# A change to a kernel

A Trainium2 kernel in Tile for eight cores. Each change is traced through the code before it is run; then its result is given, and at the end why.

## The inputs

From the reference program:

~~~python
kernel_name = 'mk_adaln_d1_jaxref_r8_cde214'
_drawn_inputs = setup_float32
def setup_float32(seed: int=0):
    np.random.seed(seed)
    _w = jnp.asarray
    def _L0_attn_setup():
        import math
        import jax, jax.numpy as jnp
        import numpy as np
        N_HEADS = 16
        D_EMBED = 128
        key = jax.random.key(0)
        ks = jax.random.split(key, 5)
        b, l, d = (2, 256, D_EMBED)
        return {'x': jax.random.normal(ks[0], (b, l, d), dtype=jnp.float32), 'w_in': jax.random.normal(ks[1], (3 * d, d), dtype=jnp.float32) * 0.02, 'b_in': jax.random.normal(ks[2], (3 * d,), dtype=jnp.float32) * 0.02, 'w_out': jax.random.normal(ks[3], (d, d), dtype=jnp.float32) * 0.02, 'b_out': jax.random.normal(ks[4], (d,), dtype=jnp.float32) * 0.02}
    _L0_attn_in = _L0_attn_setup()
    def _L0_ffn_setup():
        import jax, jax.numpy as jnp
        import numpy as np
        B, S, D, E, F = (2, 256, 128, 14, 256)
        key = jax.random.key(0)
        k = jax.random.split(key, 4)
        h = jax.random.normal(k[0], (B, S, D), dtype=jnp.float32)
        router_w = jax.random.normal(k[1], (D, E), dtype=jnp.float32) * 0.02
        w1 = jax.random.uniform(k[2], (E, D, F), dtype=jnp.float32, minval=-1.0, maxval=1.0) * float(np.sqrt(6.0 / D))
        w2 = jax.random.uniform(k[3], (E, F, D), dtype=jnp.float32, minval=-1.0, maxval=1.0) * float(np.sqrt(6.0 / F))
        b1 = jnp.zeros((E, F), dtype=jnp.float32)
        b2 = jnp.zeros((E, D), dtype=jnp.float32)
        return {'h': h, 'router_w': router_w, 'w1': w1, 'b1': b1, 'w2': w2, 'b2': b2}
    _L0_ffn_in = _L0_ffn_setup()
    _L0_c = _w((lambda *s: np.random.randn(*s).astype(np.float32) * 0.05)(32, 128))
    _L0_wmod = _w((lambda *s: np.random.randn(*s).astype(np.float32) * 0.05)(128, 6 * 128) * 128 ** (-0.5))
    _d = {'L0_attn_x': _L0_attn_in['x'], 'L0_attn_w_in': _L0_attn_in['w_in'], 'L0_attn_b_in': _L0_attn_in['b_in'], 'L0_attn_w_out': _L0_attn_in['w_out'], 'L0_attn_b_out': _L0_attn_in['b_out'], 'L0_ffn_router_w': _L0_ffn_in['router_w'], 'L0_ffn_w1': _L0_ffn_in['w1'], 'L0_ffn_b1': _L0_ffn_in['b1'], 'L0_ffn_w2': _L0_ffn_in['w2'], 'L0_ffn_b2': _L0_ffn_in['b2'], 'L0_c': _L0_c, 'L0_wmod': _L0_wmod}
    _x0 = _d['L0_attn_x']
    _d['L0_attn_x'] = jax.random.normal(jax.random.fold_in(jax.random.key(0), 1), (32, 256, 128), dtype=_x0.dtype)
    del _x0
    return _d
def setup_float32(seed=0):
    import zlib
    import numpy as np
    out = dict(_drawn_inputs(seed))
    spreads = {'L0_ffn_b1': (0.0, 2.0), 'L0_ffn_b2': (0.0, 2.0)}
    factors = {'L0_attn_w_in': 4.175, 'L0_attn_b_in': 8.0, 'L0_attn_w_out': 4.152, 'L0_attn_b_out': 8.0}
    for name, (base, spread) in spreads.items():
        noise = np.random.default_rng([zlib.crc32(name.encode()), seed]).standard_normal(out[name].shape)
        drawn = base * np.exp(spread * noise) if base else spread * noise
        out[name] = jnp.asarray(drawn.astype(out[name].dtype))
    for name, factor in factors.items():
        out[name] = (out[name] * factor).astype(out[name].dtype)
    return out
def setup_inputs():
    return {k: jnp.asarray(v).astype(jnp.bfloat16) for k, v in setup_float32(0).items()}
~~~

## The kernel

This version passes the check below.

~~~python
from concourse import bass, mybir
F32 = mybir.dt.float32
BF16 = mybir.dt.bfloat16
FP16 = mybir.dt.float16
I32 = mybir.dt.int32
ALU = mybir.AluOpType
ACT = mybir.ActivationFunctionType
AX = mybir.AxisListType
ET = mybir.EngineType
NB = 4
E = 14
CAP = 48
S = E * CAP
KP = 112
KT = S // KP
W2 = 2 * CAP
CH = [(0, 5), (5, 10), (10, 14)]
MISS = 8192.0
ROUNDS = -(-256 // CAP)
PLAN = """
0V 2V 1V W W W 6P W 18A 5P W W 7P W 4P W W 8P 13P 73V 64T 3A 14P 17A 70V 65T 77V 72V 66T 71V 9P 76V 74V 30T 75V
19V 20V 11P 67V 15P 32T 16P 78A 21V 12P 31A 140V 131T 79V 23T 139V 22T 144V 33T 80V 133T 10P 143V 27V 81P 83A
84V 119T W 24V 34V W 134A 82P 25V 28V 91T 137V 35T 48P 26V 138V 92A 87T 41P 37V W 40V 36V 88A 42P 50T 141V 142V
38V 43P 44T 29V 145A 39V 68T 55V 135T 45A 49P 53V 69T 146V 46T 56V 54V 93T 147V 57V 89T 47A 51T 148P 97V 107A
58T 95V 85T 106A 149P 86T 96V 98V 59A 52A 132T 99V 150P 100V 136T 102V 101V 154T 60V 151P 103A 186T 90T 155A 94T
152T 104V 153T 112V 105V 158T 113V 110P 109A 157T 156T 114V 61T W 159A 108P 115V W 162V W 116V 173A 111P 163V
160T 117V 161T 167V W 166V 174A 118V 164V 120T 165V 121T W 122V W 168V W 169V 123V W 62V W 170A 204V W W 206V
205T 210V 207T 171V 212V 211T 179V 63A 172V 209A 124V 213T 180V 175P 178V 198T 181V 208A 176P 215V W W 177P 214A
W 182V 238T 183V 192A 199A 184V 222T 193P 185V 239A 194V 187T 219P 236T 223A 189V 218V 229T 190V 237A 216V 224T
125A 263V 230A 265V 264T 217P 257V 225A 266T 259V 258T 191V 126V 195V 127V 260T 196V 200T 220P 128V 262A 261V
231T 268A 129V 240T 197V 130V 267A 226T 241V 221P 232A 242V 289T 227V 201A 284T 228V 290A 282T 273V 285A 274V
270P 291T 271V 283A 233T 292A 286T 235V 269P 275T 234V 288V 250T 276A 287V 243T 252V 277T 251V 272P 244V 293T
245V 278A 188T 246T 295V 279T 294V 202V 247T 203V 280V 253T X 249V 248V 255V 296T 281V 254T 297A 298V 303T 256V
299T 304A 305V 300T 306T 302V 307T 301V 309V 308V
"""
BANKS = [
    3, 2, 3, 4, 3, 3, 6, 4, 4, 3, 6, 0, 1, 2, 6, 4, 6, 2, 5, 0, 6, 4, 4, 3, 1, 3, 0, 6, 2, 0, 5, 0, 0, 5, 5, 2, 3,
    3, 5, 4, 3, 3, 5, 5, 5, 6, 3, 1, 1, 2, 2, 2, 3, 2, 1, 1, 5, 1, 1, 2, 2,
]
def input_shard_spec():
    cores = ("core_a", "core_b", "hbm")
    return {"L0_attn_x": (cores, None, None), "L0_c": (cores, None)}
def kernel(tc, ins, outs):
    nc = tc.nc
    V, A, P, T = nc.vector, nc.scalar, nc.gpsimd, nc.tensor
    out = outs[0]
    x_d, c_d, wmod_d = ins["L0_attn_x"], ins["L0_c"], ins["L0_wmod"]
    w_in_d, b_in_d = ins["L0_attn_w_in"], ins["L0_attn_b_in"]
    w_out_d, b_out_d = ins["L0_attn_w_out"], ins["L0_attn_b_out"]
    rw_d, w1_d, b1_d = ins["L0_ffn_router_w"], ins["L0_ffn_w1"], ins["L0_ffn_b1"]
    w2_d, b2_d = ins["L0_ffn_w2"], ins["L0_ffn_b2"]
    with (
        tc.sbuf_pool(name="const", bufs=1) as cp,
        tc.psum_pool(name="banks", bufs=1) as pp,
    ):
        phys = [pp.tile([128, 512], F32, name=f"bank{i}") for i in range(8)]
        made = [0]
        def bank(dt=F32):
            p = phys[BANKS[made[0]] if made[0] < len(BANKS) else made[0] % 7]
            made[0] += 1
            return p[:] if dt == F32 else p[:].bitcast(dt)
        def sb(shape, dt, name):
            return cp.tile(shape, dt, name=name)
        ops = []
        def op(**variants):
            ops.append(variants)
        ct = sb([128, NB], BF16, "ct")
        x_sb = sb([128, NB, 256], BF16, "x_sb")
        wmod = sb([128, 768], BF16, "wmod")
        wout = sb([128, 128], BF16, "wout")
        win = sb([128, 3, 128], BF16, "win")
        binc = sb([128, 3], BF16, "binc")
        bout = sb([128, 1], BF16, "bout")
        rw = sb([128, E], BF16, "rw")
        w1 = sb([128, E, 128, 2], BF16, "w1")
        w2 = sb([128, E, 2, 128], BF16, "w2")
        b1 = sb([128, 256], BF16, "b1")
        b2 = sb([E, 128], BF16, "b2")
        def load_x(h):
            nc.sync.dma_start(
                out=x_sb[:, 2 * h : 2 * h + 2, :].rearrange("p b (j d) -> p b j d", j=2),
                in_=x_d[2 * h : 2 * h + 2].rearrange("b (p j) d -> p b j d", j=2),
            )
        nc.sync.dma_start(out=ct[:], in_=c_d[:, :].rearrange("b d -> d b"))
        load_x(0)
        nc.sync.dma_start(out=wmod[:], in_=wmod_d[:, :])
        nc.sync.dma_start(out=wout[:], in_=w_out_d[:, :])
        nc.sync.dma_start(out=win[:], in_=w_in_d[:, :].rearrange("(k p) d -> p k d", p=128))
        load_x(1)
        nc.sync.dma_start(out=binc[:], in_=b_in_d[:].rearrange("(k p) -> p k", p=128))
        nc.sync.dma_start(out=bout[:], in_=b_out_d[:].rearrange("(p o) -> p o", o=1))
        nc.sync.dma_start(out=rw[:], in_=rw_d[:, :])
        V.memset(b1[:], 0.0)
        nc.sync.dma_start(out=b1[0:E], in_=b1_d[:, :])
        nc.sync.dma_start(out=b2[:], in_=b2_d[:, :])
        for lo, hi in CH:
            nc.sync.dma_start(
                out=w1[:, lo:hi].rearrange("d e f i -> d e (f i)"), in_=w1_d[lo:hi].rearrange("e d f -> d e f"))
            nc.sync.dma_start(
                out=w2[:, lo:hi].rearrange("f e i d -> f e (i d)"),
                in_=w2_d[lo:hi].rearrange("e (f i) d -> f e (i d)", i=2))
        ones = sb([128, 128], BF16, "ones")
        onesf = sb([128, 128], F32, "onesf")
        eps = sb([128, 1], F32, "eps")
        warm = sb([128, 3], F32, "warm")
        ident = sb([128, 128], BF16, "ident")
        identf = sb([128, 128], F32, "identf")
        identh = sb([128, 128], FP16, "identh")
        cen = sb([128, 128], F32, "cen")
        pick = sb([128, 3, 16, 8], BF16, "pick")
        rwf = sb([128, E], F32, "rwf")
        desc = sb([128, E], F32, "desc")
        base = sb([1, E], BF16, "base")
        upper = sb([128, 128], BF16, "upper")
        iota_s = sb([128, S], FP16, "iota_s")
        iota_p = sb([128, KT], F32, "iota_p")
        op(V=lambda: V.memset(ones[:], 1.0))
        op(V=lambda: V.memset(onesf[:], 1.0))
        op(V=lambda: V.memset(eps[:], 1e-5))
        op(A=lambda: A.activation(warm[:, 0:1], onesf[:, 0:1], ACT.Tanh))
        def diagonal(t, src):
            return P.affine_select(t[:], src[:], [[1, 128]], ALU.is_equal, 0.0, base=0, channel_multiplier=-1)
        op(P=lambda: diagonal(ident, ones))
        for k in range(3):
            op(P=lambda k=k: P.affine_select(
                pick[:, k], ones[:].rearrange("p (h i) -> p h i", h=16),
                [[24, 16], [1, 8]], ALU.is_equal, 0.0, base=16 - 128 * k, channel_multiplier=-1))
        op(P=lambda: diagonal(identf, onesf))
        op(P=lambda: P.tensor_scalar(cen[:], identf[:], -1.0 / 128, None, ALU.add))
        op(P=lambda: P.tensor_copy(rwf[:], rw[:]))
        def iota(t, step, n, first, chan):
            return P.iota(t[:], [[step, n]], base=first, channel_multiplier=chan, allow_small_or_imprecise_dtypes=True)
        op(P=lambda: iota(desc, -1, E, E, 0))
        op(P=lambda: iota(base, CAP, E, 0, 0))
        op(P=lambda: P.affine_select(upper[:], ones[:], [[1, 128]], ALU.is_gt, 0.0, base=0, channel_multiplier=-1))
        op(P=lambda: iota(iota_s, 1, S, 0, 0))
        op(P=lambda: iota(iota_p, KP, KT, 0, 1))
        op(P=lambda: P.tensor_copy(identh[:], identf[:]))
        SA, CA1, SB, CB1 = range(4)
        th = sb([128, NB], F32, "th")
        hilo = sb([128, 2, NB], BF16, "hilo")
        sc = sb([128, NB], F32, "sc")
        op(A=lambda: A.activation(th[:], ct[:], ACT.Tanh, scale=0.5))
        op(A=lambda: A.activation(warm[:, 1:2], onesf[:, 0:1], ACT.Sqrt))
        op(V=lambda: V.scalar_tensor_tensor(hilo[:, 0, :], th[:], 1.0, ct[:], ALU.add, ALU.mult))
        op(V=lambda: V.scalar_tensor_tensor(sc[:], th[:], 1.0, ct[:], ALU.add, ALU.mult))
        op(V=lambda: V.tensor_tensor(hilo[:, 1, :], sc[:], hilo[:, 0, :], ALU.subtract))
        pm = [bank(), bank()]
        def mod_matmul(n, blk):
            o = pm[n > 1][:, n * NB : (n + 1) * NB]
            lhs = wmod[:, blk * 128 : (blk + 1) * 128]
            return [T.matmul(o, lhs, hilo[:, i, :], start=(i == 0), stop=(i == 1)) for i in range(2)]
        op(T=lambda: mod_matmul(0, 2) + mod_matmul(1, 5))
        op(T=lambda: mod_matmul(2, 0) + mod_matmul(3, 1) + mod_matmul(4, 3) + mod_matmul(5, 4))
        g2 = pm[0][:, 0 : 2 * NB]
        sgn = sb([128, 2 * NB], F32, "sgn")
        mag = sb([128, 2 * NB], F32, "mag")
        hg = sb([128, 2 * NB], F32, "hg")
        gb = sb([128, NB], F32, "gb")
        mod = sb([128, 4, NB], F32, "mod")
        op(V=lambda: V.tensor_scalar(sgn[:], g2, 0.0, 0.5, ALU.is_ge, ALU.subtract))
        op(V=lambda: V.tensor_tensor(mag[:], g2, sgn[:], ALU.mult))
        op(V=lambda: V.scalar_tensor_tensor(hg[:], mag[:], 0.25, sgn[:], ALU.max, ALU.mult))
        op(V=lambda: V.tensor_scalar(mod[:].rearrange("p k b -> p (k b)"), pm[1][:, 2 * NB : 6 * NB], 0.5, None,
                                     ALU.mult))
        op(V=lambda: V.tensor_scalar(mod[:, 1:4:2], mod[:, 1:4:2], 1.0, None, ALU.add))
        op(V=lambda: V.tensor_scalar(gb[:], hg[:, NB : 2 * NB], 2.0, None, ALU.mult))
        wot = sb([128, 128], BF16, "wot")
        wv = sb([128, 129], BF16, "wv")
        gmat = sb([128, 128], BF16, "gmat")
        kcol = sb([128, 1], F32, "kcol")
        kcolb = sb([128, 1], BF16, "kcolb")
        kcoll = sb([128, 1], BF16, "kcoll")
        diag = sb([128, NB, 128], BF16, "diag")
        wb = sb([128, NB, 128], BF16, "wb")
        pwt, pv, pgg = bank(BF16), bank(), bank()
        def copy(dst, src):
            op(A=lambda: A.copy(dst, src), V=lambda: V.tensor_copy(dst, src))
        def both(fn):
            op(V=lambda: fn(V), P=lambda: fn(P))
        def affine(dst, src, scale, bias):
            op(A=lambda: A.activation(dst, src, ACT.Identity, bias=bias, scale=scale),
               V=lambda: V.tensor_scalar(dst, src, scale, bias, ALU.mult, ALU.add))
        def affine3(dst, src, scale, bias):
            op(A=lambda: A.activation(dst, src, ACT.Identity, bias=bias, scale=scale),
               V=lambda: V.tensor_scalar(dst, src, scale, bias, ALU.mult, ALU.add),
               P=lambda: P.tensor_scalar(dst, src, scale, bias, ALU.mult, ALU.add))
        op(T=lambda: [T.transpose(pwt[:, 0:128], wout[:], ident[:])])
        copy(wot[:], pwt[:, 0:128])
        op(T=lambda: [T.matmul(pv[:, 0:128], pick[:, k].rearrange("p h i -> p (h i)"), win[:, k, :],
                               start=(k == 0), stop=False) for k in range(3)])
        op(T=lambda: [T.matmul(pv[:, 128:129], pick[:, k].rearrange("p h i -> p (h i)"), binc[:, k : k + 1],
                               start=False, stop=(k == 2)) for k in range(3)])
        copy(wv[:], pv[:, 0:129])
        op(T=lambda: [T.matmul(pgg[:, 0:129], wot[:], wv[:], start=True, stop=True)])
        copy(gmat[:], pgg[:, 0:128])
        op(V=lambda: V.tensor_tensor(kcol[:], pgg[:, 128:129], bout[:], ALU.add))
        op(V=lambda: V.tensor_copy(kcolb[:], kcol[:]))
        op(V=lambda: V.tensor_tensor(kcoll[:], kcol[:], kcolb[:], ALU.subtract))
        for b in range(NB):
            both(lambda e, b=b: e.tensor_scalar(diag[:, b], ident[:], hg[:, b : b + 1], 2.0, ALU.mult, ALU.mult))
        for h in range(2):
            pe = bank()
            op(T=lambda h=h, pe=pe: [T.matmul(
                pe[:, 0:256], gmat[:], diag[:, 2 * h : 2 * h + 2].rearrange("p b d -> p (b d)"),
                start=True, stop=True)])
            copy(wb[:, 2 * h : 2 * h + 2].rearrange("p b d -> p (b d)"), pe[:, 0:256])
        rwb = sb([128, 2, NB, E], F32, "rwb")
        rwt = sb([128, NB, E], F32, "rwt")
        gr = sb([128, NB, E], F32, "gr")
        rc2, gr2, wr2 = (sb([128, 2, NB, E], BF16, n) for n in ("rc2", "gr2", "wr2"))
        for k, row in enumerate((CB1, SB)):
            both(lambda e, k=k, row=row: e.tensor_tensor(
                rwb[:, k], rwf[:].unsqueeze(1).broadcast_to([128, NB, E]),
                mod[:, row].unsqueeze(2).broadcast_to([128, NB, E]), ALU.mult))
        prw, prt, pwr = bank()[:, 0 : NB * E], bank()[:, 0 : NB * E], bank()[:, 0 : NB * E]
        def be(ap):
            return ap.rearrange("p b e -> p (b e)")
        op(T=lambda: [T.matmul(prw, cen[:], be(rwb[:, 0]), start=True, stop=True)])
        op(T=lambda: [T.matmul(prt, onesf[:], be(rwb[:, 1]), start=True, stop=True)])
        copy(be(rwt[:]), prt)
        copy(be(rc2[:, 0]), prw)
        op(V=lambda: V.tensor_tensor(be(rc2[:, 1]), prw, be(rc2[:, 0]), ALU.subtract))
        ga2 = hg[:, 0:NB].unsqueeze(2).broadcast_to([128, NB, E])
        prw3 = prw.rearrange("p (b e) -> p b e", e=E)
        op(V=lambda: V.scalar_tensor_tensor(gr[:], prw3, 2.0, ga2, ALU.mult, ALU.mult))
        copy(gr2[:, 0], gr[:])
        op(V=lambda: V.tensor_tensor(gr2[:, 1], gr[:], gr2[:, 0], ALU.subtract))
        op(T=lambda: [T.matmul(pwr, gmat[:], be(gr2[:, k]), start=(k == 0), stop=(k == 1)) for k in range(2)])
        copy(be(wr2[:, 0]), pwr)
        op(V=lambda: V.tensor_tensor(be(wr2[:, 1]), pwr, be(wr2[:, 0]), ALU.subtract))
        b2g = sb([128, NB, E], F32, "b2g")
        pb2 = bank(BF16)
        op(T=lambda: [T.transpose(pb2[:, 0:E], b2[:], ident[0:E, 0:E])])
        op(V=lambda: V.tensor_tensor(b2g[:], pb2[:, 0:E].unsqueeze(1).broadcast_to([128, NB, E]),
                                     gb[:].unsqueeze(2).broadcast_to([128, NB, E]), ALU.mult))
        x1 = sb([128, NB * 2, 128], F32, "x1")
        xn2b = sb([128, NB * 2, 128], BF16, "xn2b")
        slots = sb([128, NB * 2], F32, "slots")
        m2 = sb([128, NB * 2], F32, "m2")
        slotb = sb([128, NB, 256], FP16, "slotb")
        wgt = sb([128, NB * 2], F32, "wgt")
        pcnt = phys[7][:, 256:512]
        def norm_stats(tag, src):
            st, mv = sb([128, 4, 6], F32, tag + "s"), sb([128, 4, 2], F32, tag + "m")
            r, nm = sb([128, 4], F32, tag + "r"), sb([128, 4], F32, tag + "n")
            for t in range(4):
                op(V=lambda t=t: V.bn_stats(st[:, t], src(t)))
            for t in range(4):
                op(V=lambda t=t: V.bn_aggr(mv[:, t], st[:, t]))
            op(A=lambda: A.activation(r[:], mv[:, :, 1], ACT.Sqrt, bias=eps[:]))
            op(V=lambda: V.reciprocal(r[:], r[:]))
            op(V=lambda: V.scalar_tensor_tensor(nm[:], mv[:, :, 0], -1.0, r[:], ALU.mult, ALU.mult))
            return r, nm
        def attention(h):
            xs = x_sb[:, 2 * h : 2 * h + 2].rearrange("p b (j d) -> p (b j) d", j=2)
            xn = sb([128, 4, 128], BF16, f"xn{h}")
            ht = sb([128, 2, 256], BF16, f"ht{h}")
            px, pxt, pts = [bank(), bank()], bank(BF16), [bank(BF16), bank(BF16)]
            xt = sb([128, 4, 128], BF16, f"xt{h}")
            pl = bank()[:, 0 : 4 * E].rearrange("p (t e) -> p t e", e=E)
            for g in range(2):
                op(T=lambda g=g: [T.matmul(px[g][:, 0:256], ident[:], x_sb[:, 2 * h + g], start=True, stop=False)])
            op(T=lambda: [T.transpose(pxt[:, t * 128 : (t + 1) * 128], xs[:, t], ident[:]) for t in range(4)])
            copy(xt[:].rearrange("p t d -> p (t d)"), pxt[:, 0:512])
            for g in range(2):
                op(T=lambda g=g: [T.matmul(
                    px[g][:, 0:256].rearrange("p (j d) -> p j d", j=2), kcolb[:].broadcast_to([128, 128]),
                    diag[:, 2 * h + g].unsqueeze(1).broadcast_to([128, 2, 128]), start=False, stop=False)])
            r, nm = norm_stats(f"l1{h}", lambda t: xs[:, t])
            for t in range(4):
                affine3(xn[:, t], xs[:, t], r[:, t : t + 1], nm[:, t : t + 1])
            pair = slice(2 * h, 2 * h + 2)
            op(T=lambda: [T.matmul(pl.rearrange("p (g j) e -> p g j e", g=2), kk[:].broadcast_to([128, 128]),
                                   gr2[:, m, pair].unsqueeze(2).broadcast_to([128, 2, 2, E]),
                                   start=(n == 0), stop=False)
                          for n, (kk, m) in enumerate(((kcolb, 0), (kcoll, 0), (kcolb, 1)))])
            op(T=lambda: [T.matmul(pl[:, t], xt[:, t], rc2[:, m, 2 * h + t // 2], start=False, stop=False)
                          for t in range(4) for m in range(2)])
            for g in range(2):
                b = 2 * h + g
                op(T=lambda g=g: [T.transpose(pts[g][:, j * 128 : (j + 1) * 128], xn[:, 2 * g + j], ident[:])
                                  for j in range(2)])
                affine(ht[:, g], pts[g][:, 0:256], mod[:, CA1, b : b + 1], mod[:, SA, b : b + 1])
                op(T=lambda g=g, b=b: [
                    T.matmul(px[g][:, j * 128 : (j + 1) * 128], ht[:, g, j * 128 : (j + 1) * 128],
                             wb[:, b], start=False, stop=(j == 1)) for j in range(2)])
                op(T=lambda g=g, b=b: [
                    T.matmul(pl[:, t], ht[:, g, (t % 2) * 128 : (t % 2 + 1) * 128], wr2[:, m, b],
                             start=False, stop=(t == 3 and m == 1)) for t in range(2 * g, 2 * g + 2) for m in range(2)])
            return px, pl
        def route(h, px, pl):
            r, nm = norm_stats(f"l2{h}", lambda t: px[t // 2][:, (t % 2) * 128 : (t % 2 + 1) * 128])
            for g in range(2):
                copy(x1[:, 4 * h + 2 * g : 4 * h + 2 * g + 2].rearrange("p t d -> p (t d)"),
                     px[g][:, 0:256])
            for t in range(4):
                affine3(xn2b[:, 4 * h + t], x1[:, 4 * h + t], r[:, t : t + 1], nm[:, t : t + 1])
            lg, d = sb([128, 4, E], F32, f"lg{h}"), sb([128, 4, E], F32, f"d{h}")
            lh = sb([128, 4, E], F32, f"lh{h}")
            eq, rm = sb([128, 4, E], F32, f"eq{h}"), sb([128, 4, E], F32, f"rm{h}")
            mask = sb([128, 4, E], BF16, f"mask{h}")
            mx, slh = sb([128, 4], F32, f"mx{h}"), sb([128, 4], FP16, f"slh{h}")
            cols = slice(4 * h, 4 * h + 4)
            op(V=lambda: V.tensor_tensor(lg[:], pl, r[:].unsqueeze(2).broadcast_to([128, 4, E]), ALU.mult))
            op(V=lambda: V.tensor_tensor(
                lh[:].rearrange("p (g j) e -> p g j e", g=2), lg[:].rearrange("p (g j) e -> p g j e", g=2),
                rwt[:, 2 * h : 2 * h + 2].unsqueeze(2).broadcast_to([128, 2, 2, E]), ALU.add))
            op(V=lambda: V.tensor_reduce(mx[:], lh[:], AX.X, ALU.max))
            op(V=lambda: V.tensor_tensor(d[:], lh[:], mx[:].unsqueeze(2).broadcast_to([128, 4, E]), ALU.subtract))
            dsc = desc[:].unsqueeze(1).broadcast_to([128, 4, E])
            op(V=lambda: V.scalar_tensor_tensor(eq[:], d[:], 0.0, dsc, ALU.is_ge, ALU.mult))
            op(V=lambda: V.tensor_reduce(m2[:, cols], eq[:], AX.X, ALU.max))
            op(V=lambda: V.tensor_tensor(mask[:], dsc, m2[:, cols].unsqueeze(2).broadcast_to([128, 4, E]),
                                         ALU.is_equal))
            pr = bank()[:, 0 : 4 * E].rearrange("p (t e) -> p t e", e=E)
            op(T=lambda: [T.matmul(pr, ones[0:1, :], base[:].unsqueeze(1).broadcast_to([1, 4, E]),
                                   start=True, stop=False)])
            op(T=lambda: [T.matmul(pr, upper[:], mask[:], start=False, stop=False),
                          T.matmul(pr[:, 1:4:2], ones[:], mask[:, 0:4:2], start=False, stop=True)])
            op(T=lambda: [T.matmul(pcnt[:, (2 * h) * E : (2 * h + 2) * E].rearrange("p (g e) -> p g e", g=2),
                                   ones[:], mask[:, j:4:2], start=(j == 0), stop=(j == 1)) for j in range(2)])
            op(V=lambda: V.tensor_tensor(rm[:], pr, mask[:], ALU.mult))
            op(V=lambda: V.tensor_reduce(slots[:, cols], rm[:], AX.X, ALU.add))
            both(lambda e: e.tensor_copy(slh[:], slots[:, cols]))
            td, den = sb([128, 4, E], F32, f"td{h}"), sb([128, 4, E], F32, f"den{h}")
            inv, ex = sb([128, 4, E], F32, f"inv{h}"), sb([128, 4, E], F32, f"ex{h}")
            wsum = sb([128, 4], F32, f"wsum{h}")
            op(A=lambda: A.activation(td[:], d[:], ACT.Tanh, scale=0.5))
            both(lambda e: e.tensor_scalar(den[:], td[:], -1.0, 1.0, ALU.mult, ALU.add))
            op(V=lambda: V.reciprocal(inv[:], den[:]))
            op(V=lambda: V.scalar_tensor_tensor(ex[:], td[:], 1.0, inv[:], ALU.add, ALU.mult))
            op(V=lambda: V.tensor_reduce(wsum[:], ex[:], AX.X, ALU.add))
            op(V=lambda: V.reciprocal(wgt[:, cols], wsum[:]))
            return slh
        def slot_rows(slh, dst):
            n = dst.shape[1] // 128
            pq = bank()
            op(T=lambda: [T.matmul(pq[:, t * 128 : (t + 1) * 128], slh[:, t : t + 1].broadcast_to([128, 128]),
                                   identh[:], start=True, stop=True) for t in range(n)])
            copy(dst, pq[:, 0 : n * 128])
        def experts(groups, rows, tag, finish):
            ng = len(groups)
            w = ng * CAP
            xg = sb([128, E, ng, CAP], BF16, f"xg{tag}")
            yt = sb([128, ng, E, CAP], BF16, f"yt{tag}")
            for g, (xin, slot, cb1, sbias, gbc, b2c) in enumerate(groups):
                pg = [bank(), bank()]
                for j in range(2):
                    oh = sb([128, S], BF16, f"oh{tag}{g}{j}")
                    both(lambda e, oh=oh, j=j, slot=slot: e.tensor_scalar(
                        oh[:], iota_s[:], slot[:, j : j + 1], None, ALU.is_equal))
                    op(T=lambda oh=oh, j=j, pg=pg, xin=xin: [
                        T.matmul(pg[i][:, 0 : S // 2], xin[:, j], oh[:, i * (S // 2) : (i + 1) * (S // 2)],
                                 start=(j == 0), stop=(j == 1)) for i in range(2)])
                for i in range(2):
                    affine(xg[:, 7 * i : 7 * i + 7, g], pg[i][:, 0 : S // 2].rearrange("p (e r) -> p e r", r=CAP),
                           cb1, sbias)
            ohts = []
            for k in range(KT):
                oht = sb([128, ng * 256], BF16, f"oht{tag}{k}")
                both(lambda e, oht=oht, k=k: e.tensor_scalar(
                    oht[0:KP], rows[0:KP], iota_p[0:KP, k : k + 1], None, ALU.is_equal))
                ohts.append(oht)
            for c, (lo, hi) in enumerate(CH):
                n = (hi - lo) * w
                gl = sb([128, 2, 5 * w], BF16, f"gl{tag}{c}")
                for i in range(2):
                    ph = bank()
                    def up(i=i, ph=ph, lo=lo, hi=hi, n=n):
                        done = [T.matmul(ph[:, 0:n], b1[:].rearrange("e (f i) -> e f i", i=2)[:, :, i],
                                         ident[:, lo:hi].unsqueeze(2).broadcast_to([128, hi - lo, w]),
                                         start=True, stop=False)]
                        return done + [
                            T.matmul(ph[:, (e - lo) * w : (e - lo + 1) * w], w1[:, e, :, i],
                                     xg[:, e].rearrange("p g r -> p (g r)"), start=False, stop=(e == hi - 1))
                            for e in range(lo, hi)]
                    op(T=up)
                    op(A=lambda i=i, ph=ph, gl=gl, n=n: A.activation(gl[:, i, 0:n], ph[:, 0:n], ACT.Gelu))
                pyt = bank()
                op(T=lambda pyt=pyt, gl=gl, lo=lo, hi=hi: [
                    T.matmul(pyt[:, (e - lo) * w : (e - lo + 1) * w], w2[:, e, i],
                             gl[:, i, (e - lo) * w : (e - lo + 1) * w], start=(i == 0), stop=(i == 1))
                    for e in range(lo, hi) for i in range(2)])
                pv4 = pyt[:, 0:n].rearrange("p (e g r) -> p e g r", g=ng, r=CAP)
                for g, (xin, slot, cb1, sbias, gbc, b2c) in enumerate(groups):
                    op(V=lambda g=g, pv4=pv4, lo=lo, hi=hi, gbc=gbc, b2c=b2c: V.scalar_tensor_tensor(
                        yt[:, g, lo:hi], pv4[:, :, g], gbc,
                        b2c[:, lo:hi].unsqueeze(2).broadcast_to([128, hi - lo, CAP]), ALU.mult, ALU.add))
            for g in range(ng):
                ptr = bank(BF16).rearrange("p (k d) -> p k d", d=128)
                ys = sb([128, KT, 128], BF16, f"ys{tag}{g}")
                yf = yt[:, g].rearrange("p e r -> p (e r)")
                op(T=lambda ptr=ptr, yf=yf: [
                    T.transpose(ptr[0:KP, k], yf[:, k * KP : (k + 1) * KP], ident[:]) for k in range(KT)])
                for k0, k1 in ((0, KT // 2), (KT // 2, KT)):
                    copy(ys[0:KP, k0:k1], ptr[0:KP, k0:k1])
                pcm = bank()
                for j in range(2):
                    op(T=lambda g=g, j=j, pcm=pcm, ys=ys: [
                        T.matmul(pcm[:, j * 128 : (j + 1) * 128],
                                 ohts[k][0:KP, g * 256 + j * 128 : g * 256 + (j + 1) * 128], ys[0:KP, k],
                                 start=(k == 0), stop=(k == KT - 1)) for k in range(KT)])
                for j in range(2):
                    finish(2 * g + j, pcm[:, j * 128 : (j + 1) * 128])
        every = [sb([128, 8, 256], BF16, f"every{b}") for b in range(NB)]
        x2 = [sb([128, 256], BF16, f"x2_{b}") for b in range(NB)]
        def output(t, src):
            dst = x2[t // 2][:, (t % 2) * 128 : (t % 2 + 1) * 128]
            op(V=lambda: V.scalar_tensor_tensor(dst, src, wgt[:, t : t + 1], x1[:, t], ALU.mult, ALU.add))
        op(A=lambda: A.activation(warm[:, 2:3], onesf[:, 0:1], ACT.Gelu))
        slhs = [route(h, *attention(h)) for h in range(2)]
        rows = [slotb[:, 2 * h : 2 * h + 2].rearrange("p b t -> p (b t)") for h in range(2)]
        for h in range(2):
            slot_rows(slhs[h], rows[h])
        over = sb([128, 1], I32, "over")
        most = sb([128, 1], F32, "most")
        op(V=lambda: V.tensor_reduce(most[:], pcnt[:, 0 : NB * E], AX.X, ALU.max))
        op(V=lambda: V.tensor_scalar(over[:], most[:], float(CAP), None, ALU.is_gt))
        for h in range(2):
            experts([(xn2b[:, 2 * b : 2 * b + 2], slots[:, 2 * b : 2 * b + 2], mod[:, CB1, b : b + 1], mod[:, SB, b : b + 1],
                      gb[:, b : b + 1], b2g[:, b]) for b in (2 * h, 2 * h + 1)], rows[h], f"_{h}",
                    lambda t, src, h=h: output(4 * h + t, src))
        def overflow():
            flag = nc.values_load(over[0:1, 0:1], min_val=0, max_val=1)
            with tc.If(flag > 0):
                cur, q = sb([128, NB * 2], F32, "cur"), sb([128, NB * 2], F32, "q")
                lowm, live = sb([128, NB * 2], F32, "lowm"), sb([128, NB * 2], F32, "live")
                xin, slot = sb([128, 2, 128], BF16, "xin"), sb([128, 2], F32, "slot")
                slot16, row = sb([128, 2], FP16, "slot16"), sb([128, 256], FP16, "row")
                cols, b2c = sb([128, 3], F32, "cols"), sb([128, E], F32, "b2c")
                sums, wg = sb([128, 2, 128], F32, "sums"), sb([128, 2], F32, "wg")
                V.tensor_copy(cur[:], slots[:])
                with tc.For_i(0, ROUNDS):
                    V.scalar_tensor_tensor(q[:], m2[:], float(CAP), cur[:], ALU.mult, ALU.add)
                    V.tensor_scalar(lowm[:], q[:], float(S), MISS, ALU.is_lt, ALU.mult)
                    V.tensor_scalar(live[:], q[:], float(S + CAP), MISS, ALU.is_ge, ALU.mult)
                    V.tensor_tensor(live[:], live[:], lowm[:], ALU.add)
                    V.tensor_tensor(live[:], live[:], cur[:], ALU.add)
                    V.tensor_scalar(cur[:], cur[:], -float(CAP), None, ALU.add)
                    with tc.For_i(0, NB) as b:
                        two = bass.ds(b * 2, 2)
                        V.tensor_copy(xin[:], xn2b[:, two])
                        V.tensor_copy(slot[:], live[:, two])
                        V.tensor_copy(slot16[:], live[:, two])
                        for n, src in enumerate((mod[:, CB1], mod[:, SB], gb[:])):
                            V.tensor_copy(cols[:, n : n + 1], src[:, bass.ds(b, 1)])
                        V.tensor_copy(b2c[:], b2g[:, bass.ds(b, 1)].rearrange("p o e -> p (o e)"))
                        V.tensor_copy(wg[:], wgt[:, two])
                        V.tensor_copy(sums[:], x1[:, two])
                        def add(t, src):
                            op(V=lambda: V.scalar_tensor_tensor(
                                sums[:, t], src, wg[:, t : t + 1], sums[:, t], ALU.mult, ALU.add))
                        start = len(ops)
                        slot_rows(slot16, row[:])
                        experts([(xin, slot, cols[:, 0:1], cols[:, 1:2], cols[:, 2:3], b2c)], row, "r", add)
                        for step in ops[start:]:
                            next(iter(step.values()))()
                        V.tensor_copy(x1[:, two], sums[:])
                V.memset(wgt[:], 0.0)
        def issue(steps):
            with tc.manual_schedule(engines={ET.PE, ET.Activation, ET.DVE, ET.Pool, ET.SP}):
                for step in steps:
                    if step == "W":
                        T.matmul(phys[7][:, 0:256], ones[:], onesf[:].bitcast(BF16), start=True, stop=True)
                    else:
                        ops[int(step[:-1])][step[-1]]()
        plan = PLAN.split()
        cut = plan.index("X")
        issue(plan[:cut])
        overflow()
        issue(plan[cut + 1 :])
        with tc.collective(replica_groups=[list(range(8))], shared_outs=[t[:] for t in every], sems=NB) as cc:
            for b in range(NB):
                inc = cc.remote_dma_broadcast_einops(
                    every[b][:], x2[b][:], remote_sem=cc.sems[b], repeat="R p f -> S p R f")
                cc.wait_inc(cc.sems[b], inc, acquire=[every[b][:]])
        ov = out.rearrange("(r b) (p j) d -> b p r (j d)", b=NB, j=2)
        for b in range(NB):
            nc.sync.dma_start(out=ov[b], in_=every[b][:])
~~~

## The check

Each version is built for the chip and then run in the instruction-level simulator with its race detector on. The run must end, and the outputs must be finite and agree with the reference within bounds. A version can fail by a data race, a semaphore race, a deadlock, NaN or inf, wrong values, a read of memory that it has not written, or a refusal by the build. The simulator fills memory that was never written with NaN and refuses most reads of bytes that still belong to an earlier tile. Tile gives a tile its slot at its first write; tiles of one tag take their slots in the order in which the code first writes them, while other ready work may be reordered; a deadlock over slots is found when the kernel is built.

## Change 1, to the kernel above

~~~diff
--- before.py
+++ after.py
@@ -1,4 +1,11 @@
 from concourse import bass, mybir
+from concourse.kernels.custom_comms.operand import DstId, remote_transfer
+from concourse.libnrt import (
+    TRN2_NUM_CORES_PER_NODE,
+    PhysicalAddress,
+    get_dma_mask_from_physical,
+    logical_to_physical_core_id,
+)
 F32 = mybir.dt.float32
 BF16 = mybir.dt.bfloat16
 FP16 = mybir.dt.float16
@@ -470,11 +477,20 @@
         issue(plan[:cut])
         overflow()
         issue(plan[cut + 1 :])
+        ov = out.rearrange("(r b) (p j) d -> b p r (j d)", b=NB, j=2)
+        node = TRN2_NUM_CORES_PER_NODE
         with tc.collective(replica_groups=[list(range(8))], shared_outs=[t[:] for t in every], sems=NB) as cc:
-            for b in range(NB):
-                inc = cc.remote_dma_broadcast_einops(
-                    every[b][:], x2[b][:], remote_sem=cc.sems[b], repeat="R p f -> S p R f")
-                cc.wait_inc(cc.sems[b], inc, acquire=[every[b][:]])
-        ov = out.rearrange("(r b) (p j) d -> b p r (j d)", b=NB, j=2)
-        for b in range(NB):
-            nc.sync.dma_start(out=ov[b], in_=every[b][:])
+            for arm in tc.SwitchCoreId([ET.Pool, ET.SP], n=4 * node):
+                first = arm.logical - arm.logical % 8
+                chip = [logical_to_physical_core_id(first + r, arm.node_id_4, trn_type="TRN2") for r in range(8)]
+                rank = arm.logical % 8
+                masks = [get_dma_mask_from_physical(p, chip[0]) for p in chip]
+                to = PhysicalAddress.from_phys(chip[0])
+                for b in range(NB):
+                    cc.remote_dma_fused([remote_transfer(
+                        dst_ids=[DstId(rid=to.rid, pnc=to.pnc)], dma_engine_mask=masks[rank],
+                        remote_sem=cc.sems[b].sem, src=x2[b][:], dst=every[b][:, rank, :])])
+                if rank == 0:
+                    for b in range(NB):
+                        cc.wait_inc(cc.sems[b], sum(bin(m).count("1") for m in masks), acquire=[every[b][:]])
+                        nc.sync.dma_start(out=ov[b], in_=every[b][:])
~~~

### Trace

1. The diff, hunk by hunk.
   - Imports: adds `DstId`, `remote_transfer`, `TRN2_NUM_CORES_PER_NODE`, `PhysicalAddress`, `get_dma_mask_from_physical` and `logical_to_physical_core_id`. No buffer is touched.
   - Tail: `ov` moves above the collective, and `node` is new.
   - Collective body: the broadcast of `x2[b]` into slot S of every core's `every[b]` becomes a `remote_dma_fused` of `x2[b]` to one destination, `chip[0]`, in slot `rank`. It touches `cc.sems[0..3]`, `every[0..3]` and `x2[0..3]`.
   - Waits and stores: `cc.wait_inc` and the four stores to `ov[b]` move under `if rank == 0:`.

2. New names. `ov` is a view of `out`, with no bytes behind it other than `out` itself. `masks`, `chip`, `rank` and `to` are Python values built per arm before use. `nc.sync`, `cc.sems`, `every` and `x2` exist already. `F32`, `ET` and `NB` are defined above. Nothing is read before it is assigned.

3. Shapes. `x2[b]` is `[128, 256]` BF16, and `every[b]` is `[128, 8, 256]`. `every[b][:, rank, :]` is therefore `[128, 256]`, a row of 512 bytes at byte offset `rank*512` in each partition. For rank 0 that is bytes 0..511, for rank 3 bytes 1536..2047, for rank 7 bytes 3584..4095 of 4096. The eight slots are disjoint and cover the tile, with the last ending at its edge. Both ends are SBUF, and the dtype is equal, so there is no cast.

4. Could two senders overwrite each other on core 0? Sender r writes only slot r of each `every[b]`, and each b has its own tile. Across 8 senders and 4 tiles there are 32 disjoint blocks of 64 KiB each. Nothing overlaps.

5. Is `x2[b]` complete before the send? `output(t, src)` writes both halves on VectorE for t = 2b and 2b+1. Those are plan steps, and `issue(plan[cut + 1 :])` precedes the collective. The send names `src=x2[b][:]`, so the dependency tracker has the write and the read under one tile. The same holds for rank 0's transfer to itself.

6. Semaphore values. For b = 0, sender r uses the engines in `masks[r]`. The Trainium skill states that each participating DMA engine ends with a strongly ordered +1 that lands after that engine's data, with only the full count meaning that all data landed. Whether the fused remote form posts exactly one per mask bit is not printed; the change relies on popcount. Under that rule the total at core 0 is the sum of popcounts over r = 0..7, which is exactly the argument `sum(bin(m).count("1") for m in masks)`.

7. Can an intermediate value meet that wait? Only the 8 senders add to `cc.sems[b]`, each once, and the threshold is the full sum. If any one engine has not posted, the value is short by at least 1. The four b have separate semaphores, so an early post for b = 1 cannot fill b = 0. The suspicion of a mixed count ends at `remote_sem=cc.sems[b].sem`.

8. Is the destination the core that waits? `first = arm.logical - arm.logical % 8` gives 0 for logical 0..7 and 8 for 8..15. `chip[0]` is the physical id of `first`, and `rank == 0` holds exactly for logical `first`. Sender, mask and waiter agree. How `logical_to_physical_core_id` treats logical ids beyond one node is not printed; for the eight cores in use the ids are 0..7.

9. Could a peer's data arrive before core 0 is ready? `shared_outs=[t[:] for t in every]` still declares all four tiles. `every[b]` has no earlier accessor in the kernel, and its pool has `bufs=1` with a name of its own, so no previous tile's bytes are involved.

10. Stores on core 0. The loop for b = 0..3 does `cc.wait_inc(..., acquire=[every[b][:]])`, then `nc.sync.dma_start(out=ov[b], in_=every[b][:])`. The acquire names the tile that the store reads. `ov[b]` is p, r, (j d), that is 128 × 8 × 256, and matches. After four trips all 32 batches of core 0's `out` are written.

11. Deadlock? Ranks 1..7 have no `cc.wait_inc` in their arms, and the sums core 0 waits for come from sends that depend on no wait of core 0 other than the collective's own readiness. No cycle is visible.

12. What was removed on ranks 1..7? Before, each core received eight slots, waited four times and stored four times, filling its own `out`. Now rank 1 runs four sends, fails `if rank == 0:` and leaves. Rank 4 and rank 7 do the same. With them goes every store to `out`.

13. Does any other line write `out` on those cores? `out = outs[0]` is used only to form `ov`, and `ov` appears only in the store under `if rank == 0:`. `remote_transfer` targets `every` in SBUF. So on seven cores none of `out` is written.

14. Is `out` a single tensor shared by the eight cores? The passing version has every core store the whole result, all 32 batches, to its own `outs[0]`. `input_shard_spec` shards only `L0_attn_x` and `L0_c`; no line declares that the output belongs to core 0. On that evidence `out` is one replica per core, and seven replicas keep the fill of never-written memory, which is NaN. Whether the check inspects every replica or only core 0's is not printed.

15. Weighing. Slots, semaphore totals, destination and ordering on core 0 agree. The one visible fault is certain on every schedule if all replicas are compared: seven unwritten outputs that read as NaN. If only core 0's output is read, step 10 would make the version pass. The forecast is NaN in an output, with real doubt left by the unseen comparison.

Verdict before the run: it produces NaN or inf (chance of passing: 42 in 100).

### Result

The version passed the check.

## Why change 1 passed

A near version read memory that it had not written, or went out of bounds:

~~~text
concourse.bass_interp.WorkerFailure: Worker process crashed during simulation: 2 (exit code 1), 3 (exit code 1), 4 (exit code 1), 5 (exit code 1)
Worker 2 raised RuntimeError: Attempt to read data for sbuf tensor every0_182 (id: 62) accessed memory that's uninitialized
(The other workers' errors are in this exception's `raised`, and on stderr.)
~~~

From that version to this one:

~~~diff
--- before.py
+++ after.py
@@ -478,7 +478,8 @@
         overflow()
         issue(plan[cut + 1 :])
+        ov = out.rearrange("(r b) (p j) d -> b p r (j d)", b=NB, j=2)
         node = TRN2_NUM_CORES_PER_NODE
         with tc.collective(replica_groups=[list(range(8))], shared_outs=[t[:] for t in every], sems=NB) as cc:
-            for arm in tc.SwitchCoreId([ET.Pool], n=4 * node):
+            for arm in tc.SwitchCoreId([ET.Pool, ET.SP], n=4 * node):
                 first = arm.logical - arm.logical % 8
                 chip = [logical_to_physical_core_id(first + r, arm.node_id_4, trn_type="TRN2") for r in range(8)]
@@ -493,5 +494,3 @@
                     for b in range(NB):
                         cc.wait_inc(cc.sems[b], sum(bin(m).count("1") for m in masks), acquire=[every[b][:]])
-        ov = out.rearrange("(r b) (p j) d -> b p r (j d)", b=NB, j=2)
-        for b in range(NB):
-            nc.sync.dma_start(out=ov[b], in_=every[b][:])
+                        nc.sync.dma_start(out=ov[b], in_=every[b][:])
~~~

The easiest place to break was a read of `every[b]` on ranks 1 to 7. Each arm sends only to `to`, formed from `chip[0]`, so only the rank 0 core receives the eight slots. The line that keeps it right is the store inside `if rank == 0:`, directly after `cc.wait_inc(..., acquire=[every[b][:]])`; `ET.SP` in `tc.SwitchCoreId([ET.Pool, ET.SP], n=4 * node)` goes with a store issued on `nc.sync`.

In the near version `nc.sync.dma_start(out=ov[b], in_=every[b][:])` came after the join, so every core ran it. The join pads the arms that announced less up to the largest count, so a store there is released although no data arrived. Worker 2 failed reading `every0_182` as uninitialized; the store for b = 0 is the only line that reads `every[0]`. Workers 3, 4 and 5 are also listed.

On rank 0 the slots `every[b][:, rank, :]` are disjoint, each `cc.sems[b]` is separate, and the store waits for the full sum over `masks`. Ranks 1 to 7 write no `out`. The run passed all the same, so the check did not reject that; that it compares one core's result is an inference from the pass, as no printed line states it. The deciding rule, that a read needs bytes written on its own core, comes from the check and the message.

The trace in hindsight. The false step is the forecast in step 15, "NaN in an output". Step 14 had said that which replicas the check inspects is not printed; the stated NaN rule names memory that was never written, not which outputs are compared. Step 15 then decided this open point against the version. What the printed code did show is that no core but rank 0 reads `every`, and that the `if rank == 0:` arm gathers on one core by design, so steps 3 to 10 left no fault on a core that reads data.

Steps 11 and 12 speak of `cc.wait_inc` as a wait. It only declares the count; the store, as a later reader of the `acquire=` buffer, does the waiting. Neither step's conclusion changes. The counts in steps 3, 4 and 6 hold: 512-byte rows, 32 blocks of 64 KiB, and a total that equals the popcount sum. The pass supports the one-increment-per-mask-bit reading.

To carry over. When a broadcast becomes a gather to one core, check that every reader of the receive buffer, stores included, sits in the receiving core's arm. Treat unwritten outputs on the other cores as open unless something states which cores' outputs are compared.
